# A change to a kernel

A Trainium2 kernel in raw Bass. Each change is traced through the code before it is run; then its result is given, and at the end why.

## The inputs

From the reference program:

~~~python
kernel_name = 'mk_prb_d2_jaxref_r8_79cd21'
~~~

The reference program's inputs, by name, type and shape:

~~~text
L0_attn_hidden_states: float32 [4, 1024, 128]
L0_attn_Wq: float32 [128, 1024]
L0_attn_bq: float32 [1024]
L0_attn_Wk: float32 [128, 1024]
L0_attn_bk: float32 [1024]
L0_attn_Wv: float32 [128, 1024]
L0_attn_bv: float32 [1024]
L0_attn_Wb: float32 [128, 16]
L0_attn_bb: float32 [16]
L0_attn_Wfd: float32 [128, 16]
L0_attn_bfd: float32 [16]
L0_attn_fast_decay_bias: float32 [16]
L0_attn_Wsd: float32 [128, 16]
L0_attn_bsd: float32 [16]
L0_attn_slow_decay_bias: float32 [16]
L0_attn_Wfg: float32 [128, 16]
L0_attn_bfg: float32 [16]
L0_attn_Wsg: float32 [128, 16]
L0_attn_bsg: float32 [16]
L0_attn_Wg: float32 [128, 1024]
L0_attn_bg: float32 [1024]
L0_attn_onorm_w: float32 [64]
L0_attn_Wo: float32 [1024, 128]
L0_attn_bo: float32 [128]
L0_attn_resonance_flux: float32 []
L0_ffn_w_gate: float32 [352, 128]
L0_ffn_w_up: float32 [352, 128]
L0_ffn_w_down: float32 [128, 352]
L1_attn_y: float32 [2, 256, 128]
L1_attn_Wq: float32 [128, 128]
L1_attn_Wk: float32 [128, 128]
L1_attn_Wv: float32 [128, 128]
L1_attn_Wp: float32 [128, 128]
L1_attn_bp: float32 [128]
L1_ffn_Wg: float32 [128, 8]
L1_ffn_bg: float32 [8]
L1_ffn_W1: float32 [8, 128, 512]
L1_ffn_b1: float32 [8, 512]
L1_ffn_W2: float32 [8, 512, 128]
L1_ffn_b2: float32 [8, 128]
~~~

## The kernel

This version passes the check below. Parts that the changes do not touch are left out, as marked.

~~~python
from contextlib import ExitStack
import concourse.bass as bass
import numpy as np
from concourse import mybir
F32 = mybir.dt.float32
BF16 = mybir.dt.bfloat16
ALU = mybir.AluOpType
ACT = mybir.ActivationFunctionType
AX = mybir.AxisListType.X
ds = bass.ds
P = 128
D = 128
B, L = 4, 1024
T = B * L // P
# ... lines 15 to 19 left out
E1, HID = 8, 512
NT = T + E1 - 1
WROW = HID + HID + HID // P + D
LN_EPS = 1e-5
TB = L // P
# ... lines 25 to 38 left out
    def link(self, ins):
        self.done(ins)
        self.eng.wait_ge(self.sem, self.base + self.n)
    def end(self):
        assert self.n == self.per, (self.n, self.per)
def layer_kernel(nc, a, out):
    ctx = ExitStack()
    with ctx:
        def sem(name):
            return ctx.enter_context(nc.semaphore(name))
        def sb(name, shape, dt=F32, scope=ctx):
            return scope.enter_context(nc.sbuf_tensor(name, shape, dt))
        def dram(name, shape):
            return nc.dram_tensor(name, shape, F32, kind="Internal").ap()
# ... lines 53 to 65 left out
        xs_s = dram("xs_s", (NT * P, D))
        ys_s = dram("ys_s", (NT * P, D))
        qk_s = nc.dram_tensor("qk_s", (2, 3, P, B * L), BF16, kind="Internal").ap()
        banks = ctx.enter_context(nc.psum_tensor("banks", [P, 8 * 512], F32))
        bank = [banks[:, 512 * n:512 * n + 512] for n in range(8)]
        res = sb("res", [P, T, D])
        ident = sb("ident", [P, P])
        ones_row = sb("ones_row", [1, P])
        stats = sb("stats", [P, 4, T])
# ... lines 75 to 217 left out
        xnT1 = sb("xnT1", [P, B * L], scope=s5)
        SLOT = 9
        vaug = sb("vaug", [P, T, H1, SLOT], scope=s5)
        o_all = sb("o_all", [P, T, D], scope=s5)
        top_w = sb("top_w", [P, T], scope=s5)
        pos_i = sb("pos_i", [P, T], mybir.dt.uint32, scope=s5)
        wp1 = sb("wp1", [P, D], scope=s5)
        bp1 = sb("bp1", [P, D], scope=s5)
        oT1 = sb("oT1", [P, 2, 512], scope=s5)
        s6 = ExitStack()
        bg1 = sb("bg1", [P, E1], scope=s6)
        logit = sb("logit", [P, T, E1], scope=s6)
        rt = sb("rt", [P, 3, T, E1], scope=s6)
        rs = sb("rs", [P, 2, T], scope=s6)
        number_i = sb("number_i", [P, NT], mybir.dt.int32, scope=s6)
        number = sb("number", [P, NT], scope=s6)
        ident_b = sb("ident_b", [P, P], BF16, scope=s6)
        above = sb("above", [P, P], BF16, scope=s6)
        below = sb("below", [P, P], BF16, scope=s6)
        mx = sb("mx", [P, 2, 2, 2, TB], scope=s6)
        mx_rest = sb("mx_rest", [P, 2, TB], scope=s6)
        mxz = sb("mxz", [P, 2, TB, P], BF16, scope=s6)
        q_parts = sb("q_parts", [P, 2, 2, L], BF16, scope=s6)
# ... lines 241 to 246 stand in the diff
        part = sb("part", [P, 5], scope=sP)
        wq1 = sb("wq1", [P, P], scope=sP)
        wk1 = sb("wk1", [P, P], scope=sP)
        wvg = sb("wvg", [P, D + E1], scope=sP)
        earlier = sb("earlier", [P, P], scope=sP)
# ... lines 252 to 254 left out
        scan = sb("scan", [P, 2, PAD + T, E1], scope=sP)
        escan = sb("escan", [P, 2, E1 // 2 + E1], scope=sP)
        rank = sb("rank", [P, T, E1], scope=sP)
        times_p = sb("times_p", [P, T], scope=sP)
        full = sb("full", [P, NT, E1], scope=sP)
        start_e = sb("start_e", [P, E1], scope=sP)
        pos_f = sb("pos_f", [P, T], scope=sP)
# ... lines 262 to 277 stand in the diff
        probs = sb("probs", [P, 2, 2, TRI], scope=s6)
        s6.close()
        s5.close()
        ld = sem("ld")
        ld1 = sem("ld1")
        const_set = sem("const_set")
        v_seq = sem("v_seq")
        norm_done = sem("norm_done")
        var_done = sem("var_done")
        std_done = sem("std_done")
        sign_done = sem("sign_done")
        wq_done = sem("wq_done")
        wt_done = sem("wt_done")
        wT_done = sem("wT_done")
        xq_done = sem("xq_done")
# ... lines 293 to 298 left out
        hsign_done = sem("hsign_done")
        v_ffn = sem("v_ffn")
# ... lines 301 to 318 left out
        prj_sems = p_stored[2:4] + [res_out, res_in, ffn_added]
# ... lines 320 to 347 left out
        o_added = sem("o_added")
# ... lines 349 to 365 left out
        gate_set = sem("gate_set")
# ... lines 367 to 415 left out
        masked = [sem(f"masked{n}") for n in range(LEVELS)]
        cleared = sem("cleared")
        hi_set = sem("hi_set")
        rest_set = sem("rest_set")
        mid_set = sem("mid_set")
# ... lines 421 to 429 stand in the diff
        phases = {}
        def end_phase(eng):
            phases[eng] = phases.get(eng, 0) + 5
            eng.drain().then_inc(phase, 1)
            eng.wait_ge(phase, phases[eng])
        def tile(buf, i):
            return buf[:, i, :] if isinstance(i, int) else buf[:, ds(i, 1), :].rearrange("p a d -> p (a d)")
        def layernorm(dve, c, src, dst, turned, layer):
            tot, mean, rstd = stats[:, 0, :], stats[:, 1, :], stats[:, 2, :]
            c.link(dve.tensor_reduce(tot, src[:, :, :], AX, ALU.add))
            c.link(dve.tensor_scalar(mean, tot, 1.0 / D, None, ALU.mult))
            c.link(dve.tensor_tensor(dst[:, :, :], src[:, :, :], mean.unsqueeze(2).to_broadcast([P, T, D]), ALU.subtract))
            sq = turned[:, :].rearrange("p (t d) -> p t d", d=D)
            c.link(dve.tensor_tensor(sq, dst[:, :, :], dst[:, :, :], ALU.mult))
            c.link(dve.tensor_reduce(tot, sq, AX, ALU.add))
            dve.tensor_scalar(mean, tot, 1.0 / D, LN_EPS, ALU.mult, ALU.add).then_inc(var_done, 1)
            dve.wait_ge(std_done, layer + 1)
            c.link(dve.reciprocal(rstd, tot))
            c.link(dve.tensor_tensor(dst[:, :, :], dst[:, :, :], rstd.unsqueeze(2).to_broadcast([P, T, D]), ALU.mult))
# ... lines 449 to 476 left out
        def wait_slot(eng, x):
            if place[x] >= 3:
                kind, s, k = ring[place[x] - 3]
                if kind == "a":
                    eng.wait_ge(a_read, UNITS * s + k + 1)
                elif kind == "m":
                    eng.wait_ge(m_read, s + 1)
                else:
                    eng.wait_ge(b_read, UNITS * s + k + 1)
# ... lines 486 to 547 left out
        def chunk_sync(sp):
# ... lines 549 to 625 left out
            for e in range(2):
                sp.dma_start(pcb[64 * e:64 * e + 64, :], pc_s[e, :, :, :].rearrange("t h q -> (t h q)").partition_broadcast(64)).then_inc(pc_in, 16)
# ... lines 628 to 649 left out
            sp.dma_start(res[:, :, :].rearrange("p t d -> p (t d)"), res_s).then_inc(res_in, 16)
# ... lines 651 to 654 left out
            sp.wait_ge(nrm_out, 16)
            sp.wait_ge(o_kept, 16 * T)
            end_phase(sp)
            for e in range(2):
                for b in range(B):
# ... lines 660 to 666 stand in the diff
            pool.wait_ge(lm_set, 2)
            pool.memset(half[0:64, 0:1], 1.0).then_inc(lm_set, 1)
            pool.wait_ge(lm_set, 3)
            pool.memset(half[64:128, 1:2], 1.0).then_inc(lm_set, 1)
            pool.wait_ge(lm_set, 4)
# ... lines 672 to 1022 left out
        def chunk_dve(dve, seq):
# ... lines 1024 to 1207 left out
            for k in range(GROUPS + 1):
# ... lines 1209 to 1229 left out
                if new:
                    sum_squares(k)
                    part, q = k // 16 + 1, k % 16
# ... lines 1233 to 1261 left out
        def _(sp):
            xv = a["x"].rearrange("(t p) d -> p t d", p=P)
            for c in range(4):
                sp.dma_start(res[:, 8 * c:8 * c + 8, :], xv[:, 8 * c:8 * c + 8, :]).then_inc(ld, 16)
            sp.wait_ge(const_set, 1)
            for m, w in enumerate(("w_gate", "w_up")):
                for c in range(3):
                    rows = min(P, INNER - P * c)
                    sp.dma_start(wraw[0:rows, (3 * m + c) * P:(3 * m + c + 1) * P],
                                 a[w][P * c:P * c + rows, :]).then_inc(ld1, 16)
            sp.dma_start(wraw[:, 6 * P:NW], a["w_down"]).then_inc(ld1, 16)
# ... lines 1273 to 1275 left out
            sp.dma_start(prj[0:3, 0, :], a["bproj"].partition_broadcast(3)).then_inc(ld2, 16)
# ... lines 1277 to 1279 left out
            sp.dma_start(rf_c[:, :], a["rf"].partition_broadcast(P)).then_inc(ld2, 16)
# ... lines 1281 to 1283 left out
            sp.wait_ge(cleared, len(prj_sems))
            sp.dma_start(res_s, res[:, :, :].rearrange("p t d -> p (t d)")).then_inc(res_out, 16)
# ... lines 1286 to 1302 left out
            with capped(sp):
                sp.dma_start(rf_col[:, :], a["rf"].partition_broadcast(P)).then_inc(ld3, 16)
                for j in range(2):
                    for b in range(B):
                        p0 = j * B * H0 + b * H0
                        for buf, kind in ((gdec, 1 + j), (gout, 3 + j)):
                            sp.dma_start(buf[p0:p0 + H0, :], gates_s[kind * H0:kind * H0 + H0, b * L:b * L + L]).then_inc(ld3, 16)
# ... lines 1310 to 1319 left out
            end_phase(sp)
            for c in range(8):
                sp.dma_start(wout[:, c, :], a["Wo"][P * c:P * c + P, :]).then_inc(ld4, 16)
            sp.dma_start(bout[:, :], a["bo"].partition_broadcast(P)).then_inc(ld4, 16)
            for e in range(2):
                sp.dma_start(onw[DK * e:DK * e + DK, :], a["onorm_w"].rearrange("(d a) -> d a", a=1)).then_inc(ld4, 16)
            mt = mem_s.rearrange("(t p) n -> t p n", p=P)
            for i in range(T):
                if i >= 3:
                    sp.wait_ge(o_sq, i - 2)
# ... lines 1330 to 1376 stand in the diff
                    if j >= 8:
                        sp.wait_ge(xt_mm, j - 6)
                    w = min(2, NT - j)
                    sp.dma_start(xst[:, j // 2 % 4, 0:w, :], xs_t[j:j + w].rearrange("a p d -> p a d")).then_inc(xs_in[j // 2 % 4], 16)
# ... lines 1381 to 1386 stand in the diff
            ov = out.rearrange("(t p) d -> p t d", p=P)
            for i in range(T // 4):
                sp.wait_ge(pr_added, i + 1)
                sp.dma_start(ov[:, 4 * i:4 * i + 4, :], res[:, 4 * i:4 * i + 4, :]).then_inc(out_stored, 16)
            sp.wait_ge(out_stored, 16 * (T // 4))
        @block.gpsimd
        def _(pool):
            pool.memset(wraw[:, :], 0.0).then_inc(const_set, 1)
            pool.memset(ident[:, :], 0.0).then_inc(const_set, 1)
            pool.memset(ones_row[:, :], 1.0).then_inc(const_set, 1)
            pool.wait_ge(const_set, 3)
            pool.affine_select(out=ident[:, :], in_=ident[:, :], compare_op=ALU.not_equal, fill=1.0, base=0,
                               pattern=[[-1, P]], channel_multiplier=1).then_inc(const_set, 1)
            end_phase(pool)
            for x in prj_sems:
                pool.sem_clear(x).then_inc(cleared, 1)
# ... lines 1403 to 1414 left out
            end_phase(pool)
            chunk_pool(pool)
            with capped(pool):
# ... lines 1418 to 1423 left out
                with pool.Fori(0, L // (2 * STEPS)) as i:
                    for n in range(2):
                        pool.wait_ge(stepped[n], i + 1)
                        for b in range(B):
                            pool.dma_start(mv[b, :, ds(i * (2 * STEPS) + n * STEPS, STEPS), :], obuf[b * H0:b * H0 + H0, n, :, :])\
                                .then_inc(o_stored[n], 16)
                for n in range(2):
                    pool.wait_ge(o_stored[n], L // (2 * STEPS) * 64)
# ... lines 1432 to 1447 stand in the diff
            pool.memset(ones_pp[:, :], 1.0).then_inc(mask_set, 1)
# ... lines 1449 to 1465 stand in the diff
                pool.indirect_dma_start(xs_s[:, :], bass.IndirectOffsetOnAxis(ap=pos_i[:, t:t + 1], axis=0), xn1[:, t, :], None).then_inc(xs_out, 16)
            pool.wait_ge(pj_mm, 2 * B)
            for n in range(4):
                pool.wait_ge(y_out[n], 16 * len(range(n, NT, 4)))
            for t in range(T):
                pool.indirect_dma_start(xnT1[:, P * t:P * t + P], None, ys_s[:, :], bass.IndirectOffsetOnAxis(ap=pos_i[:, t:t + 1], axis=0)).then_inc(g_in, 16)
        @block.tensor
        def _(pe):
            pe.wait_ge(const_set, 4)
            pe.wait_ge(wq_done, 1)
            for n in range(6):
                pe.transpose(bank[n // 3][:, P * (n % 3):P * (n % 3 + 1)], wqt[:, P * n:P * (n + 1)], ident[:, :])
            for c in range(3):
                w = min(P, INNER - P * c)
                last = pe.transpose(bank[2][0:w, P * c:P * (c + 1)], wqt[:, 6 * P + P * c:6 * P + P * c + w], ident[:, :])
            last.then_inc(wt_done, 1)
            pe.wait_ge(wT_done, 3)
            def gate_up(p):
                if p == 0:
                    pe.wait_ge(xq_done, 1)
# ... lines 1486 to 1558 left out
            for i in range(T + 1):
                if i < T:
# ... lines 1561 to 1563 left out
                    for c in range(8):
                        last = pe.transpose(bank[2 * (i % 2) + c // 4][:, P * (c % 4):P * (c % 4) + P], og[:, i % 2, P * c:P * c + P], ident[:, :])
                    last.then_inc(og_turned, 1)
                if i >= 1:
                    j = i - 1
                    pe.wait_ge(ogT_set, j + 1)
                    if j >= 2:
                        pe.wait_ge(o_added, j - 1)
                    for c in range(8):
                        last = pe.matmul(bank[4 + j % 2][:, 0:D], ogT[:, j % 2, c, :], wout[:, c, :], start=(c == 0), stop=(c == 7))
                    last.then_inc(o_mm, 1)
# ... lines 1575 to 1585 stand in the diff
                        last = pe.transpose(bank[g % 2][:, P * t:P * t + P], xn1[:, 4 * g + t, :], ident[:, :])
                    last.then_inc(x1_turned, 1)
                if g >= 1:
                    k = g - 1
                    pe.wait_ge(x1T_set, k + 1)
                    if k >= 2:
                        pe.wait_ge(v_set, 2 * k - 2)
                    for t in range(4):
                        at = P * (4 * k + t)
                        last = pe.matmul(bank[2 + 2 * (k % 2) + t // 2][:, 256 * (t % 2):256 * (t % 2) + D + E1], xnT1[:, at:at + P], wvg[:, :], start=True, stop=True)
                    last.then_inc(v_mm, 1)
            pe.wait_ge(v_set, T // 2)
            def project(y):
                b, w = y // 2, (wq1, wk1)[y % 2]
                if y >= 4:
                    pe.wait_ge(rest_set, y - 3)
                for n in range(2):
                    last = pe.matmul(bank[2 * (y % 4) + n], w[:, :], xnT1[:, b * L + 512 * n:b * L + 512 * n + 512], start=True, stop=True)
                last.then_inc(pj_mm, 1)
# ... lines 1605 to 1610 stand in the diff
            pe.wait_ge(sort_read, 1)
            for y in range(3, 2 * B):
                project(y)
            pe.wait_ge(rest_set, 2 * B)
            for k in range(-1, NT + 1):
                if k + 1 < NT:
                    j = k + 1
                    pe.wait_ge(xs_in[j // 2 % 4], 16 * (j // 8 + 1))
                    if j >= 2:
                        pe.wait_ge(xt_set, j - 1)
                    pe.transpose(bank[j % 2][:, 0:P], xst[:, j // 2 % 4, j % 2, :], ident[:, :]).then_inc(xt_mm, 1)
                if 0 <= k < NT:
                    pe.wait_ge(xt_set, k + 1)
                    pe.wait_ge(wt_set, k + 1)
                    if k >= 2:
                        pe.wait_ge(h_silu, 4 * (k - 1))
                    for c in range(4):
                        last = pe.matmul(bank[2 + k % 2][:, P * c:P * c + P], wt[:, k % 3, P * c:P * c + P], xsT[:, k % 2, :], start=True, stop=True)
                    last.then_inc(h_mm, 1)
                if k >= 1:
                    j = k - 1
                    pe.wait_ge(h_silu, 4 * j + 4)
                    if j >= 2:
                        pe.wait_ge(y_set, j - 1)
                    for c in range(4):
                        last = pe.matmul(bank[4 + j % 2][:, 0:D], hT1[:, j % 2, c, :], wt[:, j % 3, HID + P * c:HID + P * c + P], start=(c == 0), stop=(c == 3))
                    last.then_inc(e_mm, 1)
            pe.wait_ge(y_set, NT)
            pe.wait_ge(c_set, 1)
            def for_maxima(s, k):
# ... lines 1641 to 1651 left out
                last.then_inc(a_mm, 1)
            def turn_maxima(s):
# ... lines 1654 to 1658 left out
                last.then_inc(m_mm, 1)
            def for_weights(s, k):
                (j, c), n, m = B_UNITS[k], (s // 2) % 2, s % 2
                at, (first, end) = slot_of(("b", s, k)), b_span(k)
                if k == 0:
                    pe.wait_ge(m_read, s + 1)
# ... lines 1665 to 1671 left out
                last.then_inc(b_mm, 1)
# ... lines 1673 to 1726 left out
        def _(act):
# ... lines 1728 to 1738 left out
            def begin_pair(p):
                act.wait_ge(x_turned, p + 1)
                act.wait_ge(gu_done, 2 * p)
                act.copy(xqT[:, :, :].rearrange("p y w -> p (y w)"), bank[0][:, 2 * P:4 * P]).then_inc(xT_done, 1)
                act.copy(xnT[:, 2 * P * p:2 * P * p + 2 * P], bank[0][:, 0:2 * P]).then_inc(xT_done, 1)
# ... lines 1744 to 1746 left out
            def sizes(p):
                act.wait_ge(hid_done, p + 1)
                act.wait_ge(hq_done, p)
                act.activation(fa[:, 0:2 * INNER], hid[:, :, :].rearrange("p y w -> p (y w)"), ACT.Abs).then_inc(hsign_done, 1)
            def signs(p):
                act.activation(fsg[:, 0:2 * INNER], hid[:, :, :].rearrange("p y w -> p (y w)"), ACT.Sign).then_inc(hsign_done, 1)
# ... lines 1753 to 1755 left out
            for p in range(FP):
# ... lines 1757 to 1761 left out
                act.copy(hqT[:, :, 0:2, :], turn2[:, :, 0:2 * P].rearrange("p y (c w) -> p y c w", c=2)).then_inc(hT_done, 1)
                act.copy(hqT[0:INNER - 2 * P, :, 2, :], turn2[0:INNER - 2 * P, :, 2 * P:3 * P]).then_inc(hT_done, 1)
# ... lines 1764 to 1767 left out
            for n in range(8):
                act.wait_ge(g_mm, n + 1)
                act.activation(gates[:, 512 * n:512 * n + 512], bank[n][0:5 * H0, :], ACT.Sigmoid, bias=bgate[:, 2:3]).then_inc(g_done, 1)
            act.wait_ge(g_done, 8)
            act.activation(sbeta[:, :], gates[0:H0, :], ACT.Sqrt).then_inc(sb_root, 1)
            act.wait_ge(bias_set, 7)
            act.wait_ge(cleared, len(prj_sems))
            for i in range(T + 1):
                if i < T:
                    if i >= 4:
                        act.wait_ge(p_stored[i % 4], 16 * (i // 4))
                    for n in range(8):
                        act.wait_ge(p_mm, 8 * i + n + 1)
                        act.activation(prj[:, i % 4, 512 * n:512 * n + 512], bank[n], ACT.Silu).then_inc(p_silu, 1)
                        if n == 2:
                            if i:
                                act.wait_ge(p_red, 3 * i - 1)
                                act.activation(prj_n[:, (i - 1) % 2, 1, :], prj_n[:, (i - 1) % 2, 0, :], ACT.Sqrt, bias=prj_eps[:, 0:1]).then_inc(p_std, 1)
                            act.wait_ge(p_silu, 8 * i + 2)
                            act.activation(prj_sq[:, 0, :], prj[:, i % 4, 0:HD], ACT.Square).then_inc(p_sq_q, 1)
                        if n == 4:
                            act.wait_ge(p_silu, 8 * i + 4)
                            act.activation(prj_sq[:, 1, :], prj[:, i % 4, HD:2 * HD], ACT.Square).then_inc(p_sq_q, 1)
            act.wait_ge(p_red, 3 * T - 1)
            act.activation(prj_n[:, (T - 1) % 2, 1, :], prj_n[:, (T - 1) % 2, 0, :], ACT.Sqrt, bias=prj_eps[:, 0:1]).then_inc(p_std, 1)
            act.wait_ge(g_stored, 16)
            for n in range(8):
                act.wait_ge(vv_turned, n + 1)
                act.activation(gates[0:H0, 512 * n:512 * n + 512], bank[n][0:H0, :], ACT.Sqrt).then_inc(vrow_root, 1)
            end_phase(act)
            chunk_act(act)
            with capped(act):
                with act.Fori(0, L // (2 * STEPS)) as i:
                    for s in range(2 * STEPS):
                        at = 2 * STEPS * i + s + 1
                        act.wait_ge(mixed, at)
                        act.activation(junk[:, :], banks[:, :], ACT.Square, accum_out=cap[:, 0:1]).then_inc(squared, 1)
                        act.wait_ge(ratio_set, at)
                        act.activation(cap[:, 2:3], cap[:, 1:2], ACT.Sqrt).then_inc(ratio_root, 1)
# ... lines 1807 to 1813 stand in the diff
                        act.wait_ge(o_var, i - 1)
                    act.activation(osq[:, i % 2, :], om[:, i % 3, 0, :], ACT.Square).then_inc(o_sq, 1)
                if 1 <= i <= T:
# ... lines 1817 to 1834 stand in the diff
                act.copy(xnT1[:, 512 * g:512 * g + 512], bank[g % 2]).then_inc(x1T_set, 1)
            act.wait_ge(r_ready1, 1)
            act.activation(rt[:, 1, :, :], rt[:, 0, :, :], ACT.Exp).then_inc(r_exp, 1)
            def keep_values(s):
                act.wait_ge(av2_mm, s + 1)
                if s >= 2:
                    act.wait_ge(ot_mm, s - 1)
                act.copy(o_turn[:, s % 2, :], bank[6][:, :]).then_inc(ot_set, 1)
# ... lines 1843 to 1858 stand in the diff
                    turn_slots(k + 1)
                if k >= 2:
                    act.wait_ge(e_mm, k - 1)
                act.wait_ge(h_mm, k + 1)
                for c in range(4):
                    act.activation(hT1[:, k % 2, c, :], bank[2 + k % 2][:, P * c:P * c + P], ACT.Silu, bias=wt[:, k % 3, 2 * HID + c:2 * HID + c + 1]).then_inc(h_silu, 1)
            for n in range(4):
                act.wait_ge(y_out[n], 16 * len(range(n, NT, 4)))
            for kind, s, k in program:
                if kind == "b":
                    if k == 0 and s >= 2:
                        act.wait_ge(av2_mm, s - 1)
# ... lines 1871 to 1873 left out
                    act.wait_ge(b_mm, UNITS * s + k + 1)
                    act.activation(probs[:, s % 2, :, at:at + w], slot_of((kind, s, k))[:, :, 0:w], ACT.Exp, scale=D1 ** -0.5).then_inc(b_read, 1)
# ... lines 1876 to 1879 left out
            for g in range(T // 4):
                act.wait_ge(o1_turned, g + 1)
                if g >= 2:
                    act.wait_ge(pr_mm, g - 1)
                act.copy(oT1[:, g % 2, :], bank[g % 2]).then_inc(o1T_set, 1)
        @block.vector
        def _(dve):
            seq = Count(dve, v_seq)
            dve.wait_ge(ld, 64)
            layernorm(dve, seq, res, xn, xnT, 0)
            dve.tensor_copy(stats[:, 3, 0:1], stats[:, 2, 0:1]).then_inc(norm_done, 1)
            xf = xn[:, :, :].rearrange("p t d -> p (t d)")
            quantize(dve, seq, xf, T * D // BLOCK, fa[:, :], fc[:, :], fsg[:, :], fsc,
                     xq[:, :, :].rearrange("p t d -> p (t d)"),
                     lambda: dve.wait_ge(sign_done, 1), lambda: dve.wait_ge(sign_done, 2)).then_inc(xq_done, 1)
            dve.wait_ge(ld1, 112)
            dve.wait_ge(xq_done, 1)
# ... lines 1897 to 1901 left out
            quantize(dve, seq, wraw[:, :], NW // BLOCK, fa[:, 0:NW], fc[:, 0:NW], fsg[:, 0:NW], fsc,
                     wqt[:, :], lambda: None, lambda: None).then_inc(wq_done, 1)
            dve.wait_ge(wq_done, 1)
            ffn = Count(dve, v_ffn)
            def hidden(p):
                dve.wait_ge(silu_done, p + 1)
                dve.wait_ge(gu_done, 2 * p + 2)
                dve.wait_ge(hsign_done, 2 * p)
                dve.tensor_tensor(hid[:, :, :], silu_g[:, :, :], up2, ALU.mult).then_inc(hid_done, 1)
            def add_down(p):
                dve.wait_ge(down_done, p + 1)
                dve.tensor_tensor(res[:, 2 * p:2 * p + 2, :], res[:, 2 * p:2 * p + 2, :], down2, ALU.add).then_inc(ffn_added, 1)
            hidden(0)
            for p in range(FP):
                dve.wait_ge(hid_done, p + 1)
                dve.wait_ge(hq_done, p)
                def sign_ready():
                    if p:
                        add_down(p - 1)
                    dve.wait_ge(hsign_done, 2 * p + 2)
                def abs_ready():
                    dve.wait_ge(hsign_done, 2 * p + 1)
# ... lines 1924 to 2037 left out
            for i in range(T + 3):
# ... lines 2039 to 2044 left out
                if 1 <= i <= T:
                    j, y = i - 1, (i - 1) % 2
                    dve.wait_ge(o_std, j + 1)
                    oc.link(dve.reciprocal(orn[:, y, :], orn[:, y, :]))
                    dve.wait_ge(o_gated, j + 1)
                    if j >= 2:
                        dve.wait_ge(og_turned, j - 1)
                    dve.tensor_tensor(og[:, y, :].rearrange("p (h d) -> p h d", d=DK), gated[:, y, :].rearrange("p (h d) -> p h d", d=DK),
                                      orn[:, y, :].unsqueeze(2).to_broadcast([P, H0, DK]), ALU.mult).then_inc(og_set, 1)
                if i >= 3:
# ... lines 2055 to 2073 stand in the diff
                v_ps = banks[:, at:at + 1024].rearrange("p (t w) -> p t w", w=256)
# ... lines 2075 to 2080 stand in the diff
            dve.tensor_tensor(rt[:, 0, :, :], logit[:, :, :], top.unsqueeze(2).to_broadcast(wide), ALU.subtract).then_inc(r_ready1, 1)
            dve.wait_ge(r_exp, 1)
            share = rt[:, 1, :, :]
            seq.link(dve.tensor_reduce(rs[:, 1, :], share, AX, ALU.add))
            seq.link(dve.reciprocal(rs[:, 0, :], rs[:, 1, :]))
            seq.link(dve.tensor_tensor(share, share, rs[:, 0, :].unsqueeze(2).to_broadcast(wide), ALU.mult))
            seq.link(dve.tensor_reduce(top_w[:, :], share, AX, ALU.max))
            best, cand = rt[:, 0, :, :], rt[:, 2, :, :]
            numbers = number[:, 0:E1].unsqueeze(1).to_broadcast(wide)
            seq.link(dve.tensor_tensor(best, share, top_w[:, :].unsqueeze(2).to_broadcast(wide), ALU.is_ge))
            seq.link(dve.scalar_tensor_tensor(out=cand, in0=numbers, scalar=-float(E1), in1=best, op0=ALU.add, op1=ALU.mult))
            seq.link(dve.tensor_reduce(rs[:, 1, :], cand, AX, ALU.min))
            dve.scalar_tensor_tensor(out=best, in0=numbers, scalar=-float(E1), in1=rs[:, 1, :].unsqueeze(2).to_broadcast(wide),
                                     op0=ALU.add, op1=ALU.is_equal).then_inc(best_set, 1)
            dve.wait_ge(sort_mm, 1)
            seq.link(dve.tensor_copy(rank[:, :, :].rearrange("p t e -> p (t e)"), bank[6][:, 0:T * E1]))
            dve.tensor_copy(scan[:, 0, PAD:PAD + T, :].rearrange("p t e -> p (t e)"), bank[7][:, 0:T * E1]).then_inc(sort_read, 1)
            dve.wait_ge(sort_read, 1)
# ... lines 2099 to 2103 left out
            seq.link(dve.tensor_scalar(times_p[:, :], number[:, 0:T], float(P), None, ALU.mult))
            by_e = full[:, 0:T, :].rearrange("p t e -> p (t e)").rearrange("p (e t) -> p e t", t=T)
            seq.link(dve.tensor_tensor(by_e, count.unsqueeze(2).to_broadcast([P, E1, T]), times_p[:, :].unsqueeze(1).to_broadcast([P, E1, T]), ALU.is_gt))
            EP = E1 // 2
            seq.link(dve.tensor_reduce(escan[:, 0, EP:EP + E1], by_e, AX, ALU.add))
            y = 0
            for step in (1, 2, 4):
                seq.link(dve.tensor_tensor(escan[:, 1 - y, EP:EP + E1], escan[:, y, EP:EP + E1], escan[:, y, EP - step:EP - step + E1], ALU.add))
                y = 1 - y
            end_e = escan[:, y, EP:EP + E1]
            seq.link(dve.tensor_scalar(start_e[:, :], escan[:, y, EP - 1:EP - 1 + E1], float(P), None, ALU.mult))
            seq.link(dve.tensor_tensor(rank[:, :, :], rank[:, :, :], before_t, ALU.add))
            seq.link(dve.tensor_tensor(rank[:, :, :], rank[:, :, :], start_e[:, :].unsqueeze(1).to_broadcast(wide), ALU.add))
            seq.link(dve.tensor_tensor(rank[:, :, :], rank[:, :, :], best, ALU.mult))
            seq.link(dve.tensor_reduce(pos_f[:, :], rank[:, :, :], AX, ALU.add))
            dve.tensor_copy(pos_i[:, :], pos_f[:, :]).then_inc(pos_set, 1)
            seq.link(dve.tensor_tensor(full[:, :, :], end_e.unsqueeze(1).to_broadcast([P, NT, E1]), number[:, :].unsqueeze(2).to_broadcast([P, NT, E1]), ALU.is_le))
# ... lines 2121 to 2141 stand in the diff
            for j in range(NT):
                dve.wait_ge(e_mm, j + 1)
                if j >= 4:
                    dve.wait_ge(y_out[j % 4], 16 * (j // 4))
                dve.tensor_tensor(ysb[:, j % 4, :], bank[4 + j % 2][:, 0:D], wt[:, j % 3, WROW - D:WROW], ALU.add).then_inc(y_set, 1)
                if j + 3 < NT:
                    take_weights(j + 3)
            onc = Count(dve, on_seq)
            def split_maxima(s):
                dve.wait_ge(a_read, UNITS * (s + 1))
                top = mx[:, s % 2, 0, :, :]
                onc.link(dve.tensor_tensor(top[:, :, 4:TB], top[:, :, 4:TB], mx[:, s % 2, 1, :, 4:TB], ALU.max))
                if s >= 2:
                    dve.wait_ge(m_mm, s - 1)
                at = [mxz[:, s % 2, :, :].rearrange("p t (g c) -> p g t c", g=2)[:, :, :, c:c + 1].rearrange("p g t c -> p g (t c)")
# ... lines 2157 to 2160 left out
                dve.tensor_tensor(at[2], mx_rest[:, :, :], at[1], ALU.subtract).then_inc(max_split, 1)
            for kind, s, k in program:
                if kind == "a":
                    (t, c), w = A_UNITS[k], a_width(k)
                    dve.wait_ge(a_mm, UNITS * s + k + 1)
                    dve.tensor_reduce(mx[:, s % 2, c, :, t:t + 1].rearrange("p e a -> p (e a)"), slot_of((kind, s, k))[:, :, 0:w], AX, ALU.max).then_inc(a_read, 1)
                    if k == UNITS - 1:
                        split_maxima(s)
                elif kind == "m":
                    dve.wait_ge(m_mm, s + 1)
                    if s >= 2:
                        dve.wait_ge(b_mm, UNITS * (s - 1))
                    dve.tensor_tensor(q_less[:, s % 2, :], q_parts[:, (s // 2) % 2, s % 2, :], slot_of((kind, s, k)).rearrange("p e w -> p (e w)"), ALU.subtract).then_inc(m_read, 1)
                elif kind == "t":
                    dve.wait_ge(ot_mm, s + 1)
# ... lines 2176 to 2178 left out
                    dve.tensor_tensor(o_all[:, b * TB:b * TB + TB, 2 * D1 * p:2 * D1 * p + 2 * D1].rearrange("p t (e d) -> p t e d", d=D1), o_ps[:, :, :, 0:D1],
                                      inv_o[:, :, :].unsqueeze(3).to_broadcast([P, TB, 2, D1]), ALU.mult).then_inc(o_norm, 1)
                    if s >= STEPS1 // 2:
                        dve.wait_ge(g_in, 16 * T)
# ... lines 2183 to 2185 left out
            for g in range(T // 4):
                dve.wait_ge(pr_mm, g + 1)
                group = res[:, 4 * g:4 * g + 4, :]
                dve.tensor_tensor(group, group, bank[2 + g % 2].rearrange("p (t d) -> p t d", d=D), ALU.add).then_inc(pr_added, 1)
def kernel(**inputs):
# ... lines 2191 to 2215 left out
    part = np.zeros((2, 64, 5), np.float32)
    for c, parts in ((0, of_q), (2, of_k)):
        for n6, level in enumerate(parts):
# ... lines 2219 to 2239 left out
~~~

## The check

Each version is built for the chip and then run in the instruction-level simulator with its race detector on. The run must end, and the outputs must be finite and agree with the reference within bounds. A version can fail by a data race, a semaphore race, a deadlock, NaN or inf, wrong values, a read of memory that it has not written, or a refusal by the build. The simulator fills memory that was never written with NaN and refuses most reads of bytes that still belong to an earlier tile. The race detector takes semaphore waits and drains, with what follows from them, as order. Queue order serves between TensorE's matmuls and transposes, except in the row-tile case below; on another engine it does not order a compute instruction's write after an earlier compute instruction's read, whatever the distance. It also counts as data races, when nothing orders them, two engines on one PSUM bank and 32-partition quadrant, reads included; two matmuls from different row tiles of one tiling mode into one bank and quadrant; and two Pool instructions in which different Q7 cores both read or both write the same 16 partitions, the cores being counted from each operand's start partition. A wait on an engine's compute instruction covers its earlier compute instructions. Most reads of SBUF or PSUM bytes last written under another tensor's name are refused, padding included.

## Change 1, to the kernel above

~~~diff
--- before.py
+++ after.py
@@ -241,6 +241,7 @@
         k_parts = sb("k_parts", [P, 2, 2, L], BF16, scope=s6)
         q_less = sb("q_less", [P, 2, L], BF16, scope=s6)
         o_turn = sb("o_turn", [P, 2, 512], scope=s6)
+        ln_out = o_turn[:, :, 0:D]
         inv_o = sb("inv_o", [P, TB, 2], scope=s6)
         sP = ExitStack()
         xn1 = sb("xn1", [P, T, D], scope=sP)
@@ -262,16 +263,16 @@
         owner_f = sb("owner_f", [P, NT], scope=sP)
         owner = sb("owner", [P, NT], mybir.dt.int32, scope=sP)
         sQ = ExitStack()
-        parts = sb("parts", [P, 2 * B, 3, L], BF16, scope=sQ)
-        rest = sb("rest", [P, 2, L], scope=sQ)
+        parts = sb("parts", [P, 4, 3, L], BF16, scope=sQ)
         sQ.close()
+        rest = o_all[:, 0:2 * TB, :].rearrange("p (n t) d -> p n (t d)", n=2)
         sE = ExitStack()
-        wall = sb("wall", [P, E1, WROW], scope=sE)
         wt = sb("wt", [P, 3, WROW], scope=sE)
         xst = sb("xst", [P, 4, 2, D], scope=sE)
         xsT = sb("xsT", [P, 2, P], scope=sE)
         hT1 = sb("hT1", [P, 2, 4, P], scope=sE)
         ysb = sb("ysb", [P, 4, D], scope=sE)
+        wall = sb("wall", [P, E1, WROW], scope=sE)
         sE.close()
         sP.close()
         TRI = TB * (TB + 1) // 2 * P
@@ -421,9 +422,12 @@
         max_split = sem("max_split")
         ffn_sems = [staged, x_turned, xT_done, gu_done, silu_done, hid_done]
         om_in, (o_sq, o_gated, wout_set) = ffn_sems[0:3], ffn_sems[3:6]
+        ln_sems = [hsign_done, wq_done, wt_done, wT_done, xq_done, ld, ld1, sign_done, v_ffn]
+        ln_sum, ln_mean, ln_centred, ln_var, ld6 = ln_sems[0:5]
+        parts_out = ln_sems[5:9]
         again = [gu_in, p_std, ka_turned, kt_kept, ss_mm, ss_kept, pb_set, pb_out, pball_in, gate_set, gate_out, cc_set, nb_in, inv_set, inv_out, pc_in, zero_set, lm_set, kq_turned, kq_kept, sq_set, nrm_mm, nrm_set, nrm_out, cf_kept, cv_set, kq_mm, g_mm2, half_set, st_set, g_kept, y_mm, ny_set, am_mm, a_kept, kc_set, z_mm] + x_mm + x_set + u_mm
         again += tw_set + masked + tile_in
-        (ld5, mask_set, c_set, x1_turned, x1T_set, v_mm, v_set, pj_mm, lo_set, parts_out, qk_in0, qk_in1, a_mm, a_read, m_mm, m_read, b_mm, b_read, av2_mm, ot_set, ot_mm, on_seq, o_norm, qk_init, r_exp, r_ready1, best_set, sort_mm, sort_read, pos_set, zero_out, xs_out, wall_in, wt_set, xt_mm, xt_set, h_mm, h_silu, e_mm, y_set, g_in, o1_turned, o1T_set, pr_mm, pr_added, out_stored) = again[0:46]
+        (ld5, mask_set, c_set, x1_turned, x1T_set, v_mm, v_set, pj_mm, lo_set, parts_out0, qk_in0, qk_in1, a_mm, a_read, m_mm, m_read, b_mm, b_read, av2_mm, ot_set, ot_mm, on_seq, o_norm, qk_init, r_exp, r_ready1, best_set, sort_mm, sort_read, pos_set, zero_out, xs_out, wall_in, wt_set, xt_mm, xt_set, h_mm, h_silu, e_mm, y_set, g_in, o1_turned, o1T_set, pr_mm, pr_added, out_stored) = again[0:46]
         xs_in, y_out = again[46:50], again[50:54]
         qk_in = [qk_in0, qk_in1]
         block = ctx.enter_context(nc.Block())
@@ -660,7 +664,7 @@
                     sp.dma_start(bn0[64 * e:64 * e + 64, b, :], nrm_s[e, TB * b:TB * b + TB, :].rearrange("c (h j) -> h c j", j=2)).then_inc(nrm_in, 16)
             end_phase(sp)
         def chunk_pool(pool):
-            for x in ffn_sems:
+            for x in ffn_sems + ln_sems:
                 pool.sem_clear(x)
             pool.memset(half[:, :], 0.0).then_inc(lm_set, 1)
             pool.memset(umask[:, :], 1.0).then_inc(lm_set, 1)
@@ -1330,47 +1334,45 @@
                     sp.wait_ge(o_gated, i - 2)
                 sp.dma_start(om[:, i % 3, 0, :], mt[i]).then_inc(om_in[i % 3], 16)
                 sp.dma_start(om[:, i % 3, 1, :], ps_v[i, :, 3 * HD:4 * HD]).then_inc(om_in[i % 3], 16)
-            end_phase(sp)
             sp.wait_ge(cleared, len(prj_sems) + len(again))
-            sp.drain()
-            xs_t = xs_s.rearrange("(t p) d -> t p d", p=P)
-            ys_t = ys_s.rearrange("(t p) d -> t p d", p=P)
             for dst, src in ((wq1, a["W1q"]), (wk1, a["W1k"])):
                 sp.dma_start(dst[:, :].rearrange("p (h d) -> p h d", d=D1), src.rearrange("p r (e c) -> p (r e) c", e=2)[:, :, 0:D1]).then_inc(ld5, 16)
             sp.dma_start(part[:, :], a["part"]).then_inc(ld5, 16)
             sp.dma_start(wvg[:, 0:D], a["W1v"]).then_inc(ld5, 16)
             sp.dma_start(wvg[:, D:D + E1], a["Wg1"]).then_inc(ld5, 16)
-            sp.dma_start(bg1[:, :], a["bg1"].partition_broadcast(P)).then_inc(ld5, 16)
-            sp.dma_start(wp1[:, :], a["W1p"]).then_inc(ld5, 16)
-            sp.dma_start(bp1[:, :], a["bp1"].rearrange("a d -> (a d)").partition_broadcast(P)).then_inc(ld5, 16)
+            sp.dma_start(wall[:, :, 0:HID], a["W1"].rearrange("e p n -> p e n")).then_inc(wall_in, 16)
+            for e in range(E1):
+                sp.dma_start(wall[:, e, HID:2 * HID].rearrange("p (c d) -> p c d", d=D), a["W2"][e].rearrange("(c p) d -> p c d", p=P)).then_inc(wall_in, 16)
+            sp.dma_start(wall[:, :, 2 * HID:2 * HID + HID // P], a["b1"]).then_inc(wall_in, 16)
+            sp.dma_start(wall[:, :, WROW - D:WROW], a["b2"].partition_broadcast(P)).then_inc(wall_in, 16)
+            end_phase(sp)
+            sp.drain()
+            xs_t = xs_s.rearrange("(t p) d -> t p d", p=P)
+            ys_t = ys_s.rearrange("(t p) d -> t p d", p=P)
+            sp.dma_start(bg1[:, :], a["bg1"].partition_broadcast(P)).then_inc(ld6, 16)
+            sp.dma_start(wp1[:, :], a["W1p"]).then_inc(ld6, 16)
+            sp.dma_start(bp1[:, :], a["bp1"].rearrange("a d -> (a d)").partition_broadcast(P)).then_inc(ld6, 16)
             sp.wait_ge(mask_set, 4)
             sp.dma_start(xs_s.rearrange("(t p) d -> p t d", p=P), zero_t[:, :].unsqueeze(1).to_broadcast([P, NT, D])).then_inc(zero_out, 16)
             for y in range(2 * B):
                 b, z = y // 2, y % 2
                 for level, ready in enumerate((hi_set, mid_set, lo_set)):
                     sp.wait_ge(ready, y + 1)
-                    sp.dma_start(qk_s[z, level, :, b * L:b * L + L], parts[:, y, level, :]).then_inc(parts_out, 16)
-            sp.wait_ge(parts_out, 16 * 6 * B)
-            sp.wait_ge(qk_init, 4)
+                    sp.dma_start(qk_s[z, level, :, b * L:b * L + L], parts[:, y % 4, level, :]).then_inc(parts_out[y % 4], 16)
             of_q, of_k = (0, 0, 1, 1, 0, 2), (0, 1, 0, 1, 2, 0)
-            def load_pairs(r):
+            def load_pairs(r, some=range(12)):
                 b, n = r // 4, r % 2
                 if r >= 2:
                     sp.wait_ge(b_mm, UNITS * (2 * r - 2))
                 for e in range(2):
                     for m in range(6):
+                        if 6 * e + m not in some:
+                            continue
                         rows = slice(64 * e + D1 * m, 64 * e + D1 * m + D1)
                         for z, level, dst in ((0, of_q[m], q_parts[rows, n, :, :]), (1, of_k[m], k_parts[rows, n, :, :])):
                             src = qk_s[z, level, :, b * L:b * L + L].rearrange("(h d) t -> d h t", d=D1)
                             h = 4 * (r % 4) + e
                             sp.dma_start(dst, src[:, h:h + 3:2, :]).then_inc(qk_in[n], 16)
-            sp.wait_ge(lo_set, 2 * B)
-            sp.dma_start(wall[:, :, 0:HID], a["W1"].rearrange("e p n -> p e n")).then_inc(wall_in, 16)
-            for e in range(E1):
-                sp.dma_start(wall[:, e, HID:2 * HID].rearrange("p (c d) -> p c d", d=D), a["W2"][e].rearrange("(c p) d -> p c d", p=P)).then_inc(wall_in, 16)
-            sp.dma_start(wall[:, :, 2 * HID:2 * HID + HID // P], a["b1"]).then_inc(wall_in, 16)
-            sp.dma_start(wall[:, :, WROW - D:WROW], a["b2"].partition_broadcast(P)).then_inc(wall_in, 16)
-            load_pairs(0)
             sp.wait_ge(xs_out, 16 * T)
             for j in range(NT + 6):
                 if j < NT and j % 2 == 0:
@@ -1381,6 +1383,12 @@
                 if j >= 6:
                     sp.wait_ge(y_set, j - 5)
                     sp.dma_start(ys_t[j - 6], ysb[:, (j - 6) % 4, :]).then_inc(y_out[(j - 6) % 4], 16)
+                if j == 8:
+                    for n in range(4):
+                        sp.wait_ge(parts_out[n], 96)
+                    sp.wait_ge(qk_init, 10)
+                if 8 <= j < 20:
+                    load_pairs(0, [j - 8])
             load_pairs(1)
             for r in range(2, STEPS1 // 2):
                 load_pairs(r)
@@ -1432,16 +1440,22 @@
             end_phase(pool)
             pool.wait_ge(ld4, 176)
             pool.tensor_scalar(wout[:, :, :], wout[:, :, :], onw[:, 0:1], None, ALU.mult).then_inc(wout_set, 1)
+            for x in again:
+                pool.sem_clear(x).then_inc(cleared, 1)
+            pool.wait_ge(cleared, len(prj_sems) + len(again))
+            pool.drain()
             for i in range(T):
                 pool.wait_ge(om_in[i % 3], 32 * (i // 3 + 1))
                 if i >= 2:
                     pool.wait_ge(og_set, i - 1)
                 pool.tensor_tensor(gated[:, i % 2, :], om[:, i % 3, 0, :], om[:, i % 3, 1, :], ALU.mult).then_inc(o_gated, 1)
+                if 4 <= i < 8:
+                    pool.memset(q_parts[:, i % 2, i // 2 % 2, :], 0.0).then_inc(qk_init, 1)
+                elif 8 <= i < 12:
+                    pool.memset(k_parts[:, i % 2, i // 2 % 2, :], 0.0).then_inc(qk_init, 1)
+                elif 12 <= i < 14:
+                    pool.memset(mxz[:, i % 2, :, :], 0.0).then_inc(mask_set, 1)
             end_phase(pool)
-            for x in again:
-                pool.sem_clear(x).then_inc(cleared, 1)
-            pool.wait_ge(cleared, len(prj_sems) + len(again))
-            pool.drain()
             pool.iota(number_i[:, :], pattern=[[1, NT]], base=0, channel_multiplier=0).then_inc(mask_set, 1)
             pool.memset(zero_t[:, :], 0.0).then_inc(mask_set, 1)
             pool.memset(earlier[:, :], 1.0).then_inc(mask_set, 1)
@@ -1449,17 +1463,14 @@
             for m in (above, below):
                 pool.memset(m[:, :], 0.0).then_inc(mask_set, 1)
             pool.memset(vaug[:, :, :, :], 1.0).then_inc(mask_set, 1)
-            pool.memset(mxz[:, :, :, :], 0.0).then_inc(mask_set, 1)
             pool.memset(scan[:, :, :, :], 0.0).then_inc(mask_set, 1)
             pool.memset(escan[:, :, :], 0.0).then_inc(mask_set, 1)
-            pool.wait_ge(mask_set, 10)
+            pool.wait_ge(mask_set, 11)
             pool.affine_select(out=earlier[:, :], in_=earlier[:, :], compare_op=ALU.is_ge, fill=0.0, base=-1,
                                pattern=[[1, P]], channel_multiplier=-1).then_inc(mask_set, 1)
             for m, (cm, step) in ((above, (1, -1)), (below, (-1, 1))):
                 pool.affine_select(out=m[:, :], in_=m[:, :], compare_op=ALU.is_ge, fill=MASKED, base=0,
                                    pattern=[[step, P]], channel_multiplier=cm).then_inc(mask_set, 1)
-            pool.memset(q_parts[:, :, :, :], 0.0).then_inc(qk_init, 1)
-            pool.memset(k_parts[:, :, :, :], 0.0).then_inc(qk_init, 1)
             pool.wait_ge(zero_out, 16)
             pool.wait_ge(pos_set, 1)
             for t in range(T):
@@ -1575,11 +1586,10 @@
             end_phase(pe)
             pe.wait_ge(cleared, len(prj_sems) + len(again))
             pe.drain()
-            pe.wait_ge(ld5, 128)
-            pe.wait_ge(norm_done, 2)
-            pe.wait_ge(mask_set, 11)
+            pe.wait_ge(ld5, 80)
             for g in range(T // 4 + 1):
                 if g < T // 4:
+                    pe.wait_ge(norm_done, 2 + g)
                     if g >= 2:
                         pe.wait_ge(x1T_set, g - 1)
                     for t in range(4):
@@ -1605,6 +1615,7 @@
             for y in range(3):
                 project(y)
             pe.wait_ge(best_set, 1)
+            pe.wait_ge(mask_set, 12)
             best = rt[:, 0, :, :].rearrange("p t e -> p (t e)")
             pe.matmul(bank[6][:, 0:T * E1], earlier[:, :], best, start=True, stop=True)
             pe.matmul(bank[7][:, 0:T * E1], ones_pp[:, :], best, start=True, stop=True).then_inc(sort_mm, 1)
@@ -1807,7 +1818,7 @@
                         act.wait_ge(lam_set, at)
                         act.activation(S[:, :, :].rearrange("p k v -> p (k v)"), banks[:, :], ACT.Copy, scale=cap[:, 5:6]).then_inc(state_set, 1)
             end_phase(act)
-            for i in range(T + 2):
+            for i in range(T + 7):
                 if i < T:
                     act.wait_ge(om_in[i % 3], 32 * (i // 3 + 1))
                     if i >= 2:
@@ -1817,18 +1828,34 @@
                     j = i - 1
                     act.wait_ge(o_var, j + 1)
                     act.activation(orn[:, j % 2, :], orn[:, j % 2, :], ACT.Sqrt, bias=on_eps[:, 0:1], scale=1.0 / DK).then_inc(o_std, 1)
-                if i >= 2:
+                if 2 <= i < T + 2:
                     j = i - 2
                     act.wait_ge(og_turned, j + 1)
                     if j >= 2:
                         act.wait_ge(o_mm, j - 1)
                     act.copy(ogT[:, j % 2, :, :].rearrange("p c d -> p (c d)"), banks[:, 1024 * (j % 2):1024 * (j % 2) + 1024]).then_inc(ogT_set, 1)
+                if 6 <= i < T + 6:
+                    j = i - 6
+                    act.wait_ge(ln_sum, j + 1)
+                    act.mul(stats[:, 1, j:j + 1], stats[:, 0, j:j + 1], -1.0 / D).then_inc(ln_mean, 1)
+                if 5 <= i < T + 5:
+                    j = i - 5
+                    act.wait_ge(o_added, j + 1)
+                    act.activation(ln_out[:, 0, :], res[:, j, :], ACT.Copy, accum_out=stats[:, 0, j:j + 1]).then_inc(ln_sum, 1)
+                if i >= 7:
+                    j = i - 7
+                    act.wait_ge(ln_centred, j + 1)
+                    act.activation(ln_out[:, 1, :], xn1[:, j, :], ACT.Square, accum_out=stats[:, 2, j:j + 1]).then_inc(ln_var, 1)
+                if 6 <= i < T + 6:
+                    j = i - 6
+                    act.wait_ge(ln_mean, j + 1)
+                    act.activation(xn1[:, j, :], res[:, j, :], ACT.Identity, bias=stats[:, 1, j:j + 1]).then_inc(ln_centred, 1)
+            act.wait_ge(var_done, 2)
+            act.activation(stats[:, 0, :], stats[:, 1, :], ACT.Sqrt).then_inc(std_done, 1)
             end_phase(act)
             act.wait_ge(cleared, len(prj_sems) + len(again))
             act.drain()
-            act.wait_ge(var_done, 2)
-            act.activation(stats[:, 0, :], stats[:, 1, :], ACT.Sqrt).then_inc(std_done, 1)
-            act.wait_ge(norm_done, 2)
+            act.wait_ge(std_done, 2)
             act.activation(top_w[:, 0:E1], stats[:, 0, 0:E1], ACT.Exp)
             for g in range(T // 4):
                 act.wait_ge(x1_turned, g + 1)
@@ -1843,16 +1870,19 @@
             for y in range(2 * B + 1):
                 if y < 2 * B:
                     act.wait_ge(pj_mm, y + 1)
-                    act.copy(parts[:, y, 0, :], banks[:, 1024 * (y % 4):1024 * (y % 4) + 1024]).then_inc(hi_set, 1)
+                    if y >= 4:
+                        act.wait_ge(parts_out[y % 4], 48)
+                    act.copy(parts[:, y % 4, 0, :], banks[:, 1024 * (y % 4):1024 * (y % 4) + 1024]).then_inc(hi_set, 1)
                 if y:
                     act.wait_ge(rest_set, y)
-                    act.copy(parts[:, y - 1, 1, :], rest[:, (y - 1) % 2, :]).then_inc(mid_set, 1)
+                    act.copy(parts[:, (y - 1) % 4, 1, :], rest[:, (y - 1) % 2, :]).then_inc(mid_set, 1)
             def turn_slots(j):
                 act.wait_ge(xt_mm, j + 1)
                 if j >= 2:
                     act.wait_ge(h_mm, j - 1)
                 act.copy(xsT[:, j % 2, :], bank[j % 2][:, 0:P]).then_inc(xt_set, 1)
-            act.wait_ge(parts_out, 16 * 6 * B)
+            for n in range(4):
+                act.wait_ge(parts_out[n], 96)
             turn_slots(0)
             for k in range(NT):
                 if k + 1 < NT:
@@ -2055,19 +2085,18 @@
                     j = i - 3
                     dve.wait_ge(o_mm, j + 1)
                     dve.tensor_tensor(tile(res, j), tile(res, j), bank[4 + j % 2][:, 0:D], ALU.add).then_inc(o_added, 1)
+            dve.wait_ge(ln_var, T)
+            dve.tensor_scalar(stats[:, 1, :], stats[:, 2, :], 1.0 / D, LN_EPS, ALU.mult, ALU.add).then_inc(var_done, 1)
+            dve.wait_ge(std_done, 2)
+            seq.link(dve.reciprocal(stats[:, 2, :], stats[:, 0, :]))
             end_phase(dve)
             dve.wait_ge(cleared, len(prj_sems) + len(again))
             dve.drain()
-            layernorm(dve, seq, res, xn1, xnT1, 1)
-            dve.tensor_copy(stats[:, 3, 0:1], stats[:, 2, 0:1]).then_inc(norm_done, 1)
-            dve.wait_ge(mask_set, 13)
-            dve.tensor_copy(ident_b[:, :], ident[:, :]).then_inc(c_set, 1)
-            seq.link(dve.tensor_copy(number[:, :], number_i[:, :]))
-            dve.wait_ge(ld5, 128)
-            dve.wait_ge(qk_init, 2)
-            for n in range(2):
-                ones = k_parts[:, n, :, :].rearrange("p a t -> p (a t)")
-                dve.tensor_scalar(ones, ones, part[:, 4:5], None, ALU.add).then_inc(qk_init, 1)
+            for g in range(T // 4):
+                four = xn1[:, 4 * g:4 * g + 4, :]
+                dve.tensor_tensor(four, four, stats[:, 2, 4 * g:4 * g + 4].unsqueeze(2).to_broadcast([P, 4, D]), ALU.mult).then_inc(norm_done, 1)
+            dve.wait_ge(mask_set, 11)
+            dve.wait_ge(ld6, 48)
             for g in range(T // 4):
                 dve.wait_ge(v_mm, g + 1)
                 at = 1024 * (1 + g % 2)
@@ -2075,6 +2104,7 @@
                 dve.tensor_copy(vaug[:, 4 * g:4 * g + 4, :, 0:D1], v_ps[:, :, 0:D].rearrange("p t (h d) -> p t h d", d=D1)).then_inc(v_set, 1)
                 dve.tensor_tensor(logit[:, 4 * g:4 * g + 4, :], v_ps[:, :, D:D + E1], bg1[:, :].unsqueeze(1).to_broadcast([P, 4, E1]), ALU.add).then_inc(v_set, 1)
             dve.wait_ge(v_set, T // 2)
+            seq.link(dve.tensor_copy(number[:, :], number_i[:, :]))
             wide = [P, T, E1]
             top = rs[:, 0, :]
             seq.link(dve.tensor_reduce(top, logit[:, :, :], AX, ALU.max))
@@ -2121,21 +2151,30 @@
             seq.link(dve.tensor_reduce(owner_f[:, :], full[:, :, :], AX, ALU.add))
             seq.link(dve.tensor_scalar(owner_f[:, :], owner_f[:, :], float(E1 - 1), None, ALU.min))
             seq.link(dve.tensor_copy(owner[:, :], owner_f[:, :]))
-            seq.link(dve.tensor_tensor(res[:, :, :], res[:, :, :], bp1[:, :].unsqueeze(1).to_broadcast([P, T, D]), ALU.add))
             for y in range(2 * B):
                 dve.wait_ge(hi_set, y + 1)
                 if y >= 2:
                     dve.wait_ge(lo_set, y - 1)
-                dve.tensor_tensor(rest[:, y % 2, :], banks[:, 1024 * (y % 4):1024 * (y % 4) + 1024], parts[:, y, 0, :], ALU.subtract).then_inc(rest_set, 1)
+                dve.tensor_tensor(rest[:, y % 2, :], banks[:, 1024 * (y % 4):1024 * (y % 4) + 1024], parts[:, y % 4, 0, :], ALU.subtract).then_inc(rest_set, 1)
                 dve.wait_ge(mid_set, y + 1)
-                dve.tensor_tensor(parts[:, y, 2, :], rest[:, y % 2, :], parts[:, y, 1, :], ALU.subtract).then_inc(lo_set, 1)
+                dve.tensor_tensor(parts[:, y % 4, 2, :], rest[:, y % 2, :], parts[:, y % 4, 1, :], ALU.subtract).then_inc(lo_set, 1)
             def take_weights(j):
                 expert = dve.value_load(owner[0:1, j:j + 1], min_val=0, max_val=E1 - 1)
                 if j >= 3:
                     dve.wait_ge(e_mm, j - 2)
                     dve.wait_ge(y_set, j - 2)
                 dve.tensor_copy(wt[:, j % 3, :], wall[:, ds(expert, 1), :].rearrange("p a n -> p (a n)")).then_inc(wt_set, 1)
+            dve.wait_ge(mask_set, 14)
+            dve.tensor_copy(ident_b[:, :], ident[:, :]).then_inc(c_set, 1)
+            dve.wait_ge(ld5, 80)
+            dve.wait_ge(qk_init, 8)
+            for n in range(2):
+                ones = k_parts[:, n, :, :].rearrange("p a t -> p (a t)")
+                dve.tensor_scalar(ones, ones, part[:, 4:5], None, ALU.add).then_inc(qk_init, 1)
+            seq.link(dve.tensor_tensor(res[:, :, :], res[:, :, :], bp1[:, :].unsqueeze(1).to_broadcast([P, T, D]), ALU.add))
             dve.wait_ge(wall_in, 16 * (E1 + 3))
+            for n in range(4):
+                dve.wait_ge(parts_out[n], 96)
             take_weights(0)
             take_weights(1)
             take_weights(2)
~~~

### Trace

1. Hunks in order.
   - `ln_out` is a view of `o_turn`.
   - `parts` shrinks from 8 to 4 slots. `rest` becomes a view of `o_all`, and `wall` moves behind `ysb` in `sE`.
   - `ln_sems` reuses nine old semaphores as ln_sum, ln_mean, ln_centred, ln_var, ld6 and four `parts_out`. `chunk_pool` clears them.
   - SP: ld5 and `wall` loads move into the output-norm phase, and bg1/wp1/bp1 go on ld6. Parts DMAs use `y % 4`. The `parts_out` and `qk_init` waits move from before the slot loop to `j == 8`, and `load_pairs(0)` is spread over j = 8..19.
   - Pool: the clears of `again` move earlier, and the memsets of q_parts, k_parts and mxz go inside the T loop.
   - PE: waits on ld5 80, norm_done 2+g, mask_set 12.
   - ACT: the loop runs to T+7 with the second layernorm inside; slot waits are added on `parts`.
   - DVE: the variance tail, scaling in groups, and a moved tail of ident_b, ones and bp1.

2. Are the reused semaphores quiet? Printed uses of `ld`, `ld1`, `wq_done`, `wt_done`, `wT_done`, `xq_done`, `sign_done`, `hsign_done` and `v_ffn` lie in the FFN part. `chunk_pool` runs after an `end_phase(pool)`, and ffn_sems are cleared in the same place. New uses come several phases later. Closed on the printed lines.

3. Are the moved clears of `again` safe? They follow the barrier before `pool.wait_ge(ld4, 176)`. Apart from the layernorm and the moved memsets, the printed om loop uses om_in, o_sq, o_gated, o_var, o_std, og_set, og_turned, ogT_set, o_mm and o_added, none of them in `again`. SP increments ld5 and wall_in only after `sp.wait_ge(cleared, len(prj_sems) + len(again))`; Pool increments qk_init after its own wait. Closed. Where the om buffers lie relative to q_parts, xn1 or wall stands in left-out lines, so no overlap can be shown there.

4. ACT layernorm, T = 32. At i=5 it waits o_added 1 and writes `ln_out[:, 0, :]` and stats[0,0]. At i=6 it waits ln_sum 1, makes the mean, sums tile 1, waits ln_mean 1 and centres tile 0. At i=7 it waits ln_centred 1 and squares tile 0.
   - Middle trip i=20: ln_sum 15, o_added 16, ln_centred 14, ln_mean 15.
   - Last trip i=38 squares tile 31 after ln_centred 32.
   - Does it deadlock on o_added? For tile i-5 PE needs ogT_set i-4, given in ACT trip i-3, and DVE's trip i-2 needs o_sq and o_std from ACT trips up to i-2. All are earlier.
   - Rewriting `ln_out[:, 0, :]` follows the wait on ln_sum. Rewriting `ln_out[:, 1, :]` follows the wait on a later ln_centred, which covers the earlier Square.

5. Variance tail. DVE waits ln_var 32 and writes stats row 1; var_done becomes 2. ACT writes row 0; std_done becomes 2. DVE writes the reciprocal into row 2. Each reuse of a row follows a wait. norm_done starts at 1 from layer 0, then rises 2..9, and PE's 2+g for g = 0..7 matches. The operands are a [P,1] bias and SBUF accumulators, legal for ScalarE.

6. Counts.
   - ld5: wq1, wk1, part and two for wvg = 80. ld6: three = 48.
   - mask_set: mxz twice = 2, iota 3, zero_t 4, earlier 5, ones_pp 6, above 7, below 8, vaug 9, scan 10, escan 11, then 12, 13, 14. SP's wait for 4 includes zero_t; PE's 12 includes `earlier`.
   - qk_init: i=4..7 covers q_parts (0,0),(1,0),(0,1),(1,1); i=8..11 the same for k_parts, so 8. DVE makes 10. All the waits agree.

7. `rest` view: `o_all[:, 0:16, :]` holds 2048 fp32, equal to 2 x 1024. It is written by DVE and read by ACT and DVE under o_all. Output normalisation writes o_all much later, behind those waits. Closed.

8. Slots of `parts`: y=4 waits parts_out[0] 48, which is three DMAs of y=0. Those need lo_set 1, which needs mid_set 1 from ACT trip 1, so no cycle arises. y=7 waits parts_out[3] 48. The second set brings each to 96. Nothing in this loop waits for 96.

9. Layout of the overlay. `parts` takes 4 x 3 x 1024 x 2 = 24576 bytes, starting where `sQ` begins; `sE` begins at the same place. WROW = 1156, so wt = 13872, xst = 4096, xsT = 1024, hT1 = 4096, ysb = 2048, total 25136. `wall` starts no earlier than 25136, past the end of parts, so its early load does not touch parts. The five smaller buffers do share bytes with parts: xst is about 13872..17968. Slot 2 of parts is 12288..18432, with levels at 12288, 14336 and 16384.

10. Who guards each overlaid buffer? wt: DVE waits all four parts_out at 96 before `take_weights(0)`. xsT and hT1: ACT waits the same four before `turn_slots(0)`. ysb follows DVE's wait. That leaves xst, written by SP DMA.

11. Is the first xst write behind the parts DMAs? SP's last parts trips are y=6, reading `parts[:, 2, level, :]` with parts_out[2] rising to 96, and y=7. Next come only `sp.wait_ge(xs_out, 16 * T)` and j=0, whose `if j >= 8` is not taken, so `xst[:, 0, 0:w, :]` is written at about 13872..14896. These bytes lie in levels 0 and 1 of slot 2, which the y=6 DMAs read. The old `sp.wait_ge(parts_out, 16 * 6 * B)` is removed; its replacement `sp.wait_ge(parts_out[n], 96)` comes at j=8, after the j=0,2,4,6 loads.

12. Does another chain order them? xs_out comes from Pool's scatters, which wait zero_out and pos_set; pos_set precedes the rest loop on DVE. lo_set 8 tells of DVE's writes. ACT's wait for parts_out[2] before y=6 is 48, meaning y=2. At j=6 SP waits y_set 1, which does reach DVE's wait for 96, but j=0, 2 and 4 were issued before it. Same-queue order is no help: the Trainium skill's DMA page says two DMAs through the same engine are not ordered and nothing orders DMAs across the 16 engines, so a completion semaphore is needed. The read by y=6 and the write to xst are unordered.

13. `load_pairs(0, [j - 8])` for j=8..19 issues 12 pairs, 24 DMAs, with both guards at j=8. Its reads of qk_s are covered by parts_out 96. No deadlock arises there, since DVE's qk_init increments come before its first take_weights.

14. Weighing: arithmetic, counts and the new layernorm hold on the printed lines. The xst loads at j=0, 2 and 4 overwrite bytes which DMAs on parts slot 2 may still be reading, and no wait stands between. The absence of order holds on every schedule, so a data race report is the forecast; bytes would be wrong only if timing fell badly.

Verdict before the run: it fails with a data race (chance of passing: 12 in 100).

### Result

The version passed the check.

## Why change 1 passed

A near version failed with a semaphore race:

~~~text
SemaphoreRace: Activation (I-37404) waits for semaphore $188 gate_set >= 48, which can be met by SP (I-2073) (incremented it to 16), SP (I-2075) (incremented it to 32), SP (I-2077) (incremented it to 48) and also by SP (I-2081) (incremented it to 80), SP (I-2083) (incremented it to 96), SP (I-2085) (incremented it to 112): on hardware the wait may pass after either.
~~~

From that version to this one (the hunks that bear on the fault; 3 others are left out):

~~~diff
--- before.py
+++ after.py
@@ -423,9 +423,10 @@
         ffn_sems = [staged, x_turned, xT_done, gu_done, silu_done, hid_done]
         om_in, (o_sq, o_gated, wout_set) = ffn_sems[0:3], ffn_sems[3:6]
-        ln_sems = [hsign_done, wq_done, wt_done, wT_done, xq_done]
-        ln_sum, ln_mean, ln_centred, ln_var, ld6 = ln_sems
+        ln_sems = [hsign_done, wq_done, wt_done, wT_done, xq_done, ld, ld1, sign_done, v_ffn]
+        ln_sum, ln_mean, ln_centred, ln_var, ld6 = ln_sems[0:5]
+        parts_out = ln_sems[5:9]
         again = [gu_in, p_std, ka_turned, kt_kept, ss_mm, ss_kept, pb_set, pb_out, pball_in, gate_set, gate_out, cc_set, nb_in, inv_set, inv_out, pc_in, zero_set, lm_set, kq_turned, kq_kept, sq_set, nrm_mm, nrm_set, nrm_out, cf_kept, cv_set, kq_mm, g_mm2, half_set, st_set, g_kept, y_mm, ny_set, am_mm, a_kept, kc_set, z_mm] + x_mm + x_set + u_mm
         again += tw_set + masked + tile_in
-        (ld5, mask_set, c_set, x1_turned, x1T_set, v_mm, v_set, pj_mm, lo_set, parts_out, qk_in0, qk_in1, a_mm, a_read, m_mm, m_read, b_mm, b_read, av2_mm, ot_set, ot_mm, on_seq, o_norm, qk_init, r_exp, r_ready1, best_set, sort_mm, sort_read, pos_set, zero_out, xs_out, wall_in, wt_set, xt_mm, xt_set, h_mm, h_silu, e_mm, y_set, g_in, o1_turned, o1T_set, pr_mm, pr_added, out_stored) = again[0:46]
+        (ld5, mask_set, c_set, x1_turned, x1T_set, v_mm, v_set, pj_mm, lo_set, parts_out0, qk_in0, qk_in1, a_mm, a_read, m_mm, m_read, b_mm, b_read, av2_mm, ot_set, ot_mm, on_seq, o_norm, qk_init, r_exp, r_ready1, best_set, sort_mm, sort_read, pos_set, zero_out, xs_out, wall_in, wt_set, xt_mm, xt_set, h_mm, h_silu, e_mm, y_set, g_in, o1_turned, o1T_set, pr_mm, pr_added, out_stored) = again[0:46]
         xs_in, y_out = again[46:50], again[50:54]
         qk_in = [qk_in0, qk_in1]
@@ -1358,5 +1359,5 @@
                 for level, ready in enumerate((hi_set, mid_set, lo_set)):
                     sp.wait_ge(ready, y + 1)
-                    sp.dma_start(qk_s[z, level, :, b * L:b * L + L], parts[:, y % 4, level, :]).then_inc(parts_out, 16)
+                    sp.dma_start(qk_s[z, level, :, b * L:b * L + L], parts[:, y % 4, level, :]).then_inc(parts_out[y % 4], 16)
             of_q, of_k = (0, 0, 1, 1, 0, 2), (0, 1, 0, 1, 2, 0)
             def load_pairs(r, some=range(12)):
@@ -1384,5 +1385,6 @@
                     sp.dma_start(ys_t[j - 6], ysb[:, (j - 6) % 4, :]).then_inc(y_out[(j - 6) % 4], 16)
                 if j == 8:
-                    sp.wait_ge(parts_out, 16 * 6 * B)
+                    for n in range(4):
+                        sp.wait_ge(parts_out[n], 96)
                     sp.wait_ge(qk_init, 10)
                 if 8 <= j < 20:
@@ -1870,5 +1872,5 @@
                     act.wait_ge(pj_mm, y + 1)
                     if y >= 4:
-                        act.wait_ge(parts_out, 16 * 3 * (y - 3))
+                        act.wait_ge(parts_out[y % 4], 48)
                     act.copy(parts[:, y % 4, 0, :], banks[:, 1024 * (y % 4):1024 * (y % 4) + 1024]).then_inc(hi_set, 1)
                 if y:
~~~

The easiest place to break was reuse of the four `parts` slots. ACT overwrites slot 0 at y=4 and must know that the three DMAs of y=0 have finished.

The near version kept one counter, `parts_out`, which is `again[9]`, the same semaphore as `gate_set`. Its `act.wait_ge(parts_out, 16 * 3 * (y - 3))` asks for 48 at y=4. The message says increments to 16, 32 and 48 can meet it, and so can later ones to 80, 96 and 112; the latter are likely y=1 and y=2 DMAs. The rule for such DMA increments is that one which the wait did not count must be ordered after the wait or after the increments that it counted.

This version counts per slot. `.then_inc(parts_out[y % 4], 16)` with `act.wait_ge(parts_out[y % 4], 48)` leaves only the three DMAs of y=0 for slot 0. Its next increments come from y=4, whose first DMA needs `hi_set` 5, which ACT gives only after that wait. The later totals of 96 are all six DMAs of a slot.

The `xst` loads at j=0, 2, 4 and 6 are not closed by any printed wait. The run reported nothing there. Whether the checker orders these DMAs from SP, or why else it is silent, is not shown (likely the former).

The trace in hindsight. Steps 11 and 12 carried the wrong forecast. They took `sp.dma_start(xst[:, j // 2 % 4, 0:w, :], ...)` against the y=6 DMAs as the expected report, from byte ranges summed by hand and from the DMA page's rule on completion. That page asks for a completion semaphore where a DMA reads what an earlier one wrote, and it orders nothing across the 16 engines. Within one queue of one engine, though, it says that when a later descriptor completes, an earlier one has finished reading. Step 12 left this out, although its pair is a read followed by a write. The check's behaviour for two DMAs of one issuing engine was also assumed. The run refutes the report, not the page, and the chip case is not run. The printed check text would not have settled this pair in favour of a pass.

Step 12 also says the `y_set` 1 wait at j=6 guards that load, and step 14 lists only j=0, 2 and 4. In the loop the load stands before `sp.wait_ge(y_set, j - 5)`, so j=6 belongs with them, as step 11 had it.

Step 8 counted to 48 and 96 and looked for a cycle, but never asked which other increments could meet the wait. That question is the one the near version failed, and `hi_set` 5 answers it here.

To carry over. When DMA reads of a buffer are cut to a few reused slots, check for each mid-stream wait that every increment it does not count is ordered after the wait or after the increments it counts. Where a wait was moved past loads into overlaid bytes, state a missing order as a chip risk apart from the forecast of the checker.
